# A change to a kernel

A Trainium2 kernel in raw Bass. Each change is traced through the code before it is run; then its result is given, and at the end why.

## The inputs

From the reference program:

~~~python
kernel_name = 'mk_flamingo_gated_d1_seqx_r8_376c1c'
~~~

The reference program's inputs, by name, type and shape:

~~~text
x: float32 [4, 256, 256]
ctx_512: float32 [4, 256, 64]
g_xattn: float32 [1]
g_ffn: float32 [1]
L0_xattn_Wq: float32 [2048, 256]
L0_xattn_w_kc_q: float32 [16, 128, 192]
L0_xattn_w_kc_kv: float32 [16, 128, 64]
L0_xattn_W_qr: float32 [16, 192, 64]
L0_xattn_W_kr: float32 [16, 64, 64]
L0_xattn_Wo: float32 [256, 2048]
L0_ffn_in_gamma: float32 [256]
L0_ffn_in_beta: float32 [256]
L0_ffn_agg_w: float32 [256, 256]
L0_ffn_agg_b: float32 [256]
L0_ffn_pn_gamma: float32 [256]
L0_ffn_pn_beta: float32 [256]
L0_ffn_d1_w: float32 [256, 1024]
L0_ffn_d1_b: float32 [1024]
L0_ffn_d2_w: float32 [1024, 256]
L0_ffn_d2_b: float32 [256]
L0_ffn_bc_w: float32 [256, 256]
L0_ffn_bc_b: float32 [256]
L0_ffn_gate_w: float32 [256, 256]
L0_ffn_gate_b: float32 [256]
L0_ffn_out_gamma: float32 [256]
L0_ffn_out_beta: float32 [256]
~~~

## The kernel

This version passes the check below. Parts that the changes do not touch are left out, as marked.

~~~python
from contextlib import ExitStack
import concourse.bass as bass
from concourse import mybir
F32 = mybir.dt.float32
F32R = mybir.dt.float32r
BF16 = mybir.dt.bfloat16
ALU = mybir.AluOpType
ACT = mybir.ActivationFunctionType
AX = mybir.AxisListType
P = 128
NB, S, D = 4, 256, 256
H, K, DC, DCQ, R = 16, 128, 64, 192, 64
HID = 1024
STEPS = 4
NU = NB * S // P
KB = D // P
LB = S // P
HG = 4
NG = H // HG
JQ = DCQ // 2
HB = HID // P
EPS_BLOCK, EPS_FFN = 1e-5, 1e-6
PROBS_BUFS = 3
OUT_BUFS = 3
# ... lines 25 to 30 stand in the diff
    "kv_rope": -6.85, "g_tanh": 0.89, ("wkrT", 0): -3.4, ("wkrT", 1): -3.45, ("kvT", 0): -2.4, ("kvT", 1): -1.66,
    ("vecT", 0): 1.76,
}
# ... lines 34 to 39 left out
FIRST_PAIR = {
    "x_stats": -23.23, "x_norm": -2.53, "xT": -0.19,
}
PAIR = {
# ... lines 44 to 50 stand in the diff
    "st": 0.04, "pv": 1.37, ("ctxT", 0): 4.31, ("ctxT", 1): 5.15, "out": 5.95, "y_norm": 6.3, "yT": 6.66,
    "gate": 7.56,
}
# ... lines 54 to 64 left out
MOVED = {
# ... lines 66 to 78 left out
    ("woT", 6): 0.14, ("xT", 0): -0.27, ("xT", 1): -0.08, ("xT", 3): 0.05, ("x_norm", 2): -0.02,
    ("x_norm", 5): 0.34, ("x_norm", 6): -0.28, ("x_norm", 7): -0.03, ("x_stats", 0): -1.05, ("x_stats", 1): 0.0,
    ("x_stats", 2): -0.07, ("x_stats", 5): 0.06, ("x_stats", 7): 0.13, ("yT", 0): 0.27, ("yT", 1): 0.03,
# ... lines 82 to 97 stand in the diff
        at.append((tick + MOVED.get(entry[:2], 0), len(at), entry))
    for i in range(2):
        put(ONCE["wkrT", i], "wkrT", i)
    put(ONCE["kv_rope"], "kv_rope")
# ... lines 102 to 113 left out
    for U in range(NU // 2):
        start, pair = (UNIT_START[2 * U], PAIR) if U else (0, FIRST_PAIR)
        for u in (2 * U, 2 * U + 1):
            put(start + pair["x_stats"], "x_stats", u)
            put(start + pair["x_norm"], "x_norm", u)
        put(start + pair["xT"], "xT", U)
        for g in range(NG):
            put(start + g * GQ_PITCH + PAIR["gq"] if U else FOLD_A_START[g] + FOLD_A["gq"], "gq", U, g)
# ... lines 122 to 128 stand in the diff
        after, pitch = (AFTER_LAST, LAST_PITCH) if u == NU - 1 else (AFTER, 1)
        for g in range(NG):
            put(start + g * pitch, "st", u, g, 0)
# ... lines 132 to 160 left out
def gated_cross_attention_ffn(nc, t, out):
    plan = make_plan()
    place, turn = {}, {}
# ... lines 164 to 174 left out
    with ExitStack() as ctx:
        def sb(name, shape, dt=F32, stack=ctx):
            return stack.enter_context(nc.sbuf_tensor(name, shape, dt))
        def sem(name):
            return ctx.enter_context(nc.semaphore(name))
        ps = ctx.enter_context(nc.psum_tensor("ps", [P, 8, 512], F32))
        consts = sb("consts", [P, P + 2 * LB * DC])
        ident = consts[:, 0:P]
        rope_cos = consts[:, P:P + LB * DC].rearrange("p (l d) -> p l d", l=LB)
        rope_sin = consts[:, P + LB * DC:P + 2 * LB * DC].rearrange("p (l d) -> p l d", l=LB)
        kv1 = sb("kv1", [P, NB, LB, DC + 1])
        kv_hi2 = sb("kv_hi2", [P, NB, S], F32R)
        kv_lo = sb("kv_lo", [P, NB, S], F32R)
        x = sb("x", [P, NU, D])
        xn = sb("xn", [P, 2, D])
# ... lines 190 to 206 left out
        out_beta = sb("out_beta", [P, D])
        g_raw = sb("g_raw", [P, 2])
        g_tanh = sb("g_tanh", [P, 2])
# ... lines 210 to 212 left out
        rstd = sb("rstd", [P, jobs])
# ... lines 214 to 216 left out
        prob_sum_inv = sb("prob_sum_inv", [P, HG])
        yT = sb("yT", [P, KB, P])
        last_rows = sb("last_rows", [NB, D])
# ... lines 220 to 222 left out
        thoughtT = sb("thoughtT", [P, KB, NB])
# ... lines 224 to 226 left out
        hid_in = sb("hid_in", [P, HB, NB])
        hid = sb("hid", [P, HB, NB])
        hid_rest = sb("hid_rest", [P, HB, NB])
# ... lines 230 to 237 stand in the diff
        wkr = sb("wkr", [P, H // 2, R], F32, stage)
        wkrT = sb("wkrT", [R, H * DC], F32, stage)
        wqr = sb("wqr", [JQ, H, 2, R], F32, stage)
# ... lines 241 to 244 left out
        AT = sb("AT", [P, 2, HG // 2, D], F32, stage)
        wq = sb("wq", [P, H, D], F32, stage)
        wo = sb("wo", [P, KB, H * K], F32, stage)
# ... lines 248 to 263 stand in the diff
        full = [sem(f"full{i}") for i in range(8)]
        free = [sem(f"free{i}") for i in range(8)]
        hi_done = sem("hi_done")
        ident_in, rope_in, ctx_in, row_pick_in = sem("ident_in"), sem("rope_in"), sem("ctx_in"), sem("row_pick_in")
        x_in = [sem(f"x_in{i}") for i in range(3)]
        wkr_in = sem("wkr_in")
        wqr_in = [sem(f"wqr_in{g}") for g in range(NG)]
        wkcq_in = [sem(f"wkcq_in{i}") for i in range(2 * NG)]
        wq_in = [sem(f"wq_in{g}") for g in range(NG)]
        wo_in = [sem(f"wo_in{i}") for i in range(2)]
        wkckv_in = sem("wkckv_in")
        vec_in, g_in, small_in = sem("vec_in"), sem("g_in"), sem("small_in")
        gate_w_in, agg_w_in, bc_w_in = sem("gate_w_in"), sem("agg_w_in"), sem("bc_w_in")
        d1_in, d2_in = sem("d1_in"), sem("d2_in")
        w_parts_made = sem("w_parts_made")
        kv_dup_in = sem("kv_dup_in")
# ... lines 280 to 286 stand in the diff
        q_hi_cleared = sem("q_hi_cleared")
        g_tanh_made = sem("g_tanh_made")
        out_scaled = sem("out_scaled")
        stats_made = sem("stats_made")
        rstd_made = sem("rstd_made")
        x_normed, y_normed, c_normed = sem("x_normed"), sem("y_normed"), sem("c_normed")
        gated = sem("gated")
        hid_in_made = sem("hid_in_made")
        gelu_made = sem("gelu_made")
        beta_added = sem("beta_added")
        fin_made = sem("fin_made")
        dve_chain, pool_chain = sem("dve_chain"), sem("pool_chain")
        def bank(e):
            return ps[:, place[e], :]
        def claim(pe, e):
            if turn[e]:
                pe.wait_ge(free[place[e]], turn[e])
        def filled(eng, e):
# ... lines 305 to 314 stand in the diff
                for i in range(2):
                    two = slice(HG * g + 2 * i, HG * g + 2 * i + 2)
                    sp.dma_start(wkcq[:, two, :], t["L0_xattn_w_kc_q"].rearrange("h k q -> k h q")[:, two, :]
# ... lines 318 to 321 left out
                if g == 0:
                    sp.dma_start(wkr[:, :, :], t["L0_xattn_W_kr"].rearrange("(g two) d r -> (two d) g r", two=2)
                                 ).then_inc(wkr_in, 16)
# ... lines 325 to 335 stand in the diff
                             ).then_inc(wo_in[i], 16)
                if i == 0:
                    sp.dma_start(wkckv[:, :, :], t["L0_xattn_w_kc_kv"].rearrange("h k d -> k h d")
                                 ).then_inc(wkckv_in, 16)
            sp.dma_start(g_raw[:, 0:1], t["g_xattn"].partition_broadcast(P)).then_inc(g_in, 16)
            sp.dma_start(g_raw[:, 1:2], t["g_ffn"].partition_broadcast(P)).then_inc(g_in, 16)
            for i in range(2):
# ... lines 343 to 349 stand in the diff
            sp.dma_start(agg_b[:, :], t["L0_ffn_agg_b"].partition_broadcast(NB)).then_inc(small_in, 16)
            sp.dma_start(d2_b[:, :], t["L0_ffn_d2_b"].partition_broadcast(NB)).then_inc(small_in, 16)
# ... lines 352 to 355 left out
            sp.dma_start(vec_rows[8:16, :], t["L0_ffn_d1_b"].rearrange("(b p) -> b p", p=P)).then_inc(vec_in, 16)
            sp.dma_start(gate_w[:, :, :], t["L0_ffn_gate_w"].rearrange("(b p) n -> p b n", p=P)
# ... lines 358 to 364 stand in the diff
                    filled(sp, ("foldB", NG - 1))
                    sp.dma_start(w_rest[:, :].rearrange("p (b n) -> p b n", b=KB),
                                 t["L0_ffn_d1_w"].rearrange("(b p) n -> p b n", p=P)).then_inc(d1_in, 16)
                    sp.dma_start(row_pick[:, :, :], t["row_pick"]).then_inc(row_pick_in, 16)
# ... lines 369 to 372 left out
                if e[0] == "q_hi_load":
                    u = e[1]
                    sp.wait_ge(hi_done, split_n[("gq", u // 2, NG - 1)])
# ... lines 376 to 401 stand in the diff
        def _(pool):
            chained = [0]
            def link(ins):
                chained[0] += 1
                ins.then_inc(pool_chain, 1)
# ... lines 407 to 413 stand in the diff
                    pool.wait_ge(rope_in, 16)
                    pool.wait_ge(ctx_in, 16)
                    half = DC // 2
                    for b in range(NB):
# ... lines 418 to 423 left out
                        pool.tensor_tensor(kv, kv, rope_t[:, :, :], ALU.add).then_inc(kv_made, 1)
                        pool.wait_ge(kv_made, b + 1)
                if e[0] in STATS:
                    n = job[e]
                    rows = NB if e[0] == "c_stats" else P
# ... lines 429 to 433 left out
                if e[0] == "w_parts":
                    _, i, c = e
                    pool.wait_ge(d2_in if i else d1_in, 16)
                    cols = slice(c * KB * HID // W_CHUNKS, (c + 1) * KB * HID // W_CHUNKS)
# ... lines 438 to 443 left out
                if e == ("out", 0):
                    pool.wait_ge(g_tanh_made, 1)
                    pool.wait_ge(small_in, 16 * 6)
                    pool.tensor_scalar(out_gamma[:, :], out_gamma[:, :], g_tanh[:, 1:2], None, ALU.mult
# ... lines 448 to 454 stand in the diff
                name = e[0]
                if name == "g_tanh":
                    act.wait_ge(g_in, 32)
                    act.activation(g_tanh[:, :], g_raw[:, :], ACT.Tanh).then_inc(g_tanh_made, 1)
                if name == "kvT":
                    filled(act, e)
                    bs = slice(2 * e[1], 2 * e[1] + 2)
                    act.activation(kv_hi2[0:64, bs, :].rearrange("p b l -> p (b l)"), bank(e)[0:64, :], ACT.Copy
                                   ).then_inc(hi_done, 1)
                if name == "xT":
                    filled(act, e)
                    act.activation(xT_hi[:, :, :].rearrange("p k q -> p (k q)"), bank(e), ACT.Copy
                                   ).then_inc(hi_done, 1)
                if name == "wkrT":
                    filled(act, e)
                    act.activation(wkrT[:, 512 * e[1]:512 * e[1] + 512], bank(e)[0:R, :], ACT.Copy
                                   ).then_inc(free[place[e]], 1)
                if name == "wkcqT" and e[2] == 0:
                    filled(act, e)
                    act.activation(wkcqT[:, e[1] % 2, 0:2].rearrange("p h j k -> p (h j k)"), bank(e)[0:JQ, :],
                                   ACT.Copy).then_inc(free[place[e]], 1)
                if name == "qk":
                    filled(act, e)
                    act.activation(qk[:, e[1] % 2, :], bank(e)[:, 0:HG * DC], ACT.Copy).then_inc(free[place[e]], 1)
                if name == "foldAT":
                    filled(act, e)
                    act.activation(AT[:, e[1] % 2].rearrange("p g m -> p (g m)"), bank(e), ACT.Copy
                                   ).then_inc(free[place[e]], 1)
                if name == "foldA":
                    filled(act, e)
                    cols = slice(HG * DC * e[1], HG * DC * (e[1] + 1))
                    act.activation(A_hi[:, :, cols], bank(e).rearrange("p (k n) -> p k n", k=KB), ACT.Copy
                                   ).then_inc(hi_done, 1)
                if name == "woT" and e[1] % 2 == 0:
                    filled(act, e)
                    act.activation(woT[:, e[1] % 4].rearrange("p h m -> p (h m)"), bank(e), ACT.Copy
                                   ).then_inc(free[place[e]], 1)
                if name == "foldB":
                    filled(act, e)
                    act.activation(B_hi[:, 2 * e[1]:2 * e[1] + 2, :].rearrange("p g m -> p (g m)"), bank(e), ACT.Copy
# ... lines 495 to 505 stand in the diff
                                   ).then_inc(free[place[e]], 1)
                if name == "st":
                    _, u, g, lb = e
                    n = u * NG + g
                    if n >= PROBS_BUFS:
                        m = n - PROBS_BUFS
                        filled(act, ("pv", m // NG, m % NG))
                    filled(act, e)
# ... lines 514 to 521 stand in the diff
                                   ).then_inc(free[place[e]], 1)
                if name == "gate":
                    u = e[1]
                    taken(act, e)
                    act.activation(gt[:, u, :], gt[:, u, :], ACT.Tanh, scale=0.5).then_inc(gated, 1)
                if name == "up":
                    act.wait_ge(hid_in_made, e[1] + 1)
# ... lines 529 to 535 stand in the diff
            chained = [0]
            def link(ins):
                chained[0] += 1
                ins.then_inc(dve_chain, 1)
                dve.wait_ge(dve_chain, chained[0])
            def stats(rows, src, e):
                if stats_n[e] > 1:
                    dve.wait_ge(stats_made, stats_n[e] - 1)
                link(dve.bn_stats(bn6[0:rows, 0, :], src))
                dve.bn_aggr(mean_var[0:rows, job[e], :], bn6[0:rows, 0, :]).then_inc(stats_made, 1)
            def normalise(rows, dst, src, e):
                n = job[e]
                dve.wait_ge(rstd_made, stats_n[e])
                return dve.tensor_scalar(dst, src, mean_var[0:rows, n, 0:1], rstd[0:rows, n:n + 1], ALU.subtract,
                                         ALU.mult)
# ... lines 551 to 555 left out
            link(dve.memset(kv_lo[64:P, :, :].bitcast(F32), 0.0))
            dve.memset(kv_lo[64:65, :, :].bitcast(F32), 1.0).then_inc(ones_row, 1)
            for e in plan:
# ... lines 559 to 570 stand in the diff
                    dve.tensor_tensor(kv_lo[0:64, bs, :].rearrange("p b l -> p (b l)"), bank(e)[0:64, :],
                                      kv_hi2[0:64, bs, :].rearrange("p b l -> p (b l)").bitcast(F32), ALU.subtract
                                      ).then_inc(free[place[e]], 1)
                if name == "xT":
                    dve.wait_ge(hi_done, split_n[e])
                    dve.tensor_tensor(xT_lo[:, :, :].rearrange("p k q -> p (k q)"), bank(e),
                                      xT_hi[:, :, :].rearrange("p k q -> p (k q)").bitcast(F32), ALU.subtract
                                      ).then_inc(free[place[e]], 1)
                if name == "wkcqT" and e[2] == 1:
                    filled(dve, e)
                    dve.tensor_copy(wkcqT[:, e[1] % 2, 2:4].rearrange("p h j k -> p (h j k)"), bank(e)[0:JQ, :]
                                    ).then_inc(free[place[e]], 1)
                if name == "qrT":
                    filled(dve, e)
                    dve.tensor_copy(qrT[:, e[1] % 2, :], bank(e)[0:R, :]).then_inc(free[place[e]], 1)
                if name == "foldA":
                    dve.wait_ge(hi_done, split_n[e])
                    cols = slice(HG * DC * e[1], HG * DC * (e[1] + 1))
                    dve.tensor_tensor(A_lo[:, :, cols], bank(e).rearrange("p (k n) -> p k n", k=KB),
                                      A_hi[:, :, cols].bitcast(F32), ALU.subtract).then_inc(free[place[e]], 1)
                if name == "woT" and e[1] % 2 == 1:
                    filled(dve, e)
                    dve.tensor_copy(woT[:, e[1] % 4].rearrange("p h m -> p (h m)"), bank(e)
                                    ).then_inc(free[place[e]], 1)
                if name == "foldB":
                    dve.wait_ge(hi_done, split_n[e])
                    gs = slice(2 * e[1], 2 * e[1] + 2)
                    dve.tensor_tensor(B_lo[:, gs, :].rearrange("p g m -> p (g m)"), bank(e),
                                      B_hi[:, gs, :].rearrange("p g m -> p (g m)").bitcast(F32), ALU.subtract
                                      ).then_inc(free[place[e]], 1)
                if name == "vecT":
                    filled(dve, e)
# ... lines 603 to 614 stand in the diff
                    dve.reduce_max(row_max[:, s % 2, 2 * j:2 * j + 2], bank(e).rearrange("p (h l) -> p h l", h=2), AX.X
                                   ).then_inc(free[place[e]], 1)
                if name == "pv":
                    _, u, g = e
                    if (u, g) != (0, 0):
                        taken(dve, ("pv", u, g - 1) if g else ("pv", u - 1, NG - 1))
# ... lines 621 to 651 stand in the diff
                    filled(dve, e)
                    dve.tensor_tensor(gt[:, e[1], :], bank(e)[:, 0:D], gate_b[:, :], ALU.add
# ... lines 654 to 661 stand in the diff
                    normalise(NB, thought_norm[:, :], (last_rows if k == 0 else thought)[:, :], ("c_stats", k)
                              ).then_inc(c_normed, 1)
                    if k:
                        link(dve.tensor_tensor(thought_bias[:, :], thought[:, :], d2_b[:, :], ALU.add))
                if name == "thoughtT":
                    k = e[1]
                    filled(dve, e)
                    cols = bank(e)[:, 0:KB * NB].rearrange("p (k b) -> p k b", k=KB)
                    if k == STEPS + 1:
                        dve.tensor_copy(thoughtT[:, :, :], cols).then_inc(free[place[e]], 1)
                    else:
# ... lines 673 to 676 left out
                        ins.then_inc(free[place[e]], 1)
# ... lines 678 to 681 left out
                if name == "agg":
                    filled(dve, e)
                    dve.tensor_tensor(thought[:, :], bank(e)[0:NB, 0:D], agg_b[:, :], ALU.add
                                      ).then_inc(free[place[e]], 1)
                    taken(dve, e)
                if name == "up":
                    filled(dve, e)
                    parts = bank(e)[:, 0:HB * PARTS * NB].rearrange("p (j i b) -> p j b i", j=HB, i=PARTS)
                    dve.tensor_reduce(hid_sum[:, :, :], parts, AX.X, ALU.add).then_inc(free[place[e]], 1)
# ... lines 691 to 694 left out
                if name == "down":
# ... lines 696 to 699 left out
                    dve.tensor_reduce(down_sumT[:, :, :], parts, AX.X, ALU.add).then_inc(free[place[e]], 1)
                if name == "downT":
                    filled(dve, e)
                    dve.tensor_tensor(thought[:, :], bank(e)[0:NB, 0:D], thought_bias[:, :], ALU.add
                                      ).then_inc(free[place[e]], 1)
                    taken(dve, e)
                if name == "bc":
                    filled(dve, e)
                    link(dve.tensor_tensor(bc4[:, :], bank(e)[0:NB, 0:D], bc_b[:, :], ALU.add))
                    dve.tensor_scalar(bc4[:, :], bc4[:, :], 0.5, None, ALU.mult).then_inc(free[place[e]], 1)
                if name == "f_pre":
# ... lines 711 to 725 stand in the diff
                    u, n = e[1], f_norm_n[e]
                    if n > OUT_BUFS:
                        dve.wait_ge(stored[(n - 1) % OUT_BUFS], 16 * ((n - 1) // OUT_BUFS))
                    f, i = fin[:, (n - 1) % OUT_BUFS, :], job[("f_pre", u)]
                    dve.wait_ge(stats_made, stats_n[("f_pre", u)])
                    link(dve.scalar_tensor_tensor(f, fin_in[:, u % 2, :], mean_var[:, i, 0:1], out_gamma[:, :],
# ... lines 732 to 738 stand in the diff
            def split_product(dst, a_hi, a_lo, b_hi, b_lo, first, last):
                pe.matmul(dst, a_hi, b_lo, start=first, stop=False)
                pe.matmul(dst, a_hi, b_hi, start=False, stop=False)
                return pe.matmul(dst, a_lo, b_hi, start=False, stop=last)
            for e in plan:
                name = e[0]
                done = full[place[e]] if e in place else None
                if e in place:
                    claim(pe, e)
                if name == "kvT":
                    pe.wait_ge(kv_made, 2 * e[1] + 2)
                    for i in range(2 * LB):
                        b, lb = 2 * e[1] + i // LB, i % LB
                        ins = pe.transpose(bank(e)[0:DC, i * P:(i + 1) * P], kv1[:, b, lb, 0:DC], ident)
                    ins.then_inc(done, 1)
                if name == "xT":
                    U = e[1]
                    pe.wait_ge(x_normed, 2 * U + 2)
# ... lines 757 to 760 left out
                    ins.then_inc(done, 1)
                if name == "wkrT":
# ... lines 763 to 765 left out
                    ins.then_inc(done, 1)
                if name == "wkcqT":
                    _, g, i = e
# ... lines 769 to 775 left out
                    ins.then_inc(done, 1)
# ... lines 777 to 797 left out
                if name == "foldAT":
# ... lines 799 to 805 left out
                    ins.then_inc(done, 1)
                if name == "foldA":
# ... lines 808 to 813 left out
                    ins.then_inc(done, 1)
                if name == "woT":
# ... lines 816 to 822 left out
                    ins.then_inc(done, 1)
                if name == "foldB":
# ... lines 825 to 832 left out
                    ins.then_inc(done, 1)
                if name == "vecT":
                    pe.wait_ge(vec_in, 16 * 5)
                    pe.transpose(bank(e)[:, 0:16], vec_rows[:, :], ident[0:16, 0:16]).then_inc(done, 1)
                if name == "gq":
                    _, U, j = e
# ... lines 839 to 846 left out
                    ins.then_inc(done, 1)
                if name == "smax":
                    _, s, j = e
                    if j == 0 and s == 0:
# ... lines 851 to 883 stand in the diff
                    taken(pe, ("st", u, g, LB - 1))
                    taken(pe, ("st", u, g, 0))
                    for hh in range(HG):
                        for lb in range(LB):
# ... lines 888 to 910 stand in the diff
                    ins.then_inc(done, 1)
                if name == "yT":
                    u = e[1]
                    pe.wait_ge(y_normed, y_norm_n[("y_norm", u)])
# ... lines 915 to 917 left out
                    ins.then_inc(done, 1)
                if name == "gate":
# ... lines 920 to 925 left out
                    ins.then_inc(done, 1)
                if name == "thoughtT":
                    k = e[1]
                    src = thought_norm if k <= STEPS else thought
# ... lines 930 to 938 left out
                    ins.then_inc(done, 1)
                if name in ("agg", "bc"):
# ... lines 941 to 946 left out
                    ins.then_inc(done, 1)
                if name == "up":
# ... lines 949 to 957 left out
                    ins.then_inc(done, 1)
                if name == "down":
# ... lines 960 to 968 left out
                    ins.then_inc(done, 1)
                if name == "downT":
                    taken(pe, ("down", e[1]))
                    for kb in range(KB):
                        ins = pe.transpose(bank(e)[0:NB, kb * P:(kb + 1) * P], down_sumT[:, kb, :], ident)
                    ins.then_inc(done, 1)
# ... lines 975 to 981 stand in the diff
_INS = ["x", "ctx_512", "g_xattn", "g_ffn", "L0_xattn_Wq", "L0_xattn_w_kc_q", "L0_xattn_w_kc_kv", "L0_xattn_W_qr",
        "L0_xattn_W_kr", "L0_xattn_Wo", "L0_ffn_in_gamma", "L0_ffn_in_beta", "L0_ffn_agg_w", "L0_ffn_agg_b",
        "L0_ffn_pn_gamma", "L0_ffn_pn_beta", "L0_ffn_d1_w", "L0_ffn_d1_b", "L0_ffn_d2_w", "L0_ffn_d2_b",
        "L0_ffn_bc_w", "L0_ffn_bc_b", "L0_ffn_gate_w", "L0_ffn_gate_b", "L0_ffn_out_gamma", "L0_ffn_out_beta"]
def shape_constants():
# ... lines 987 to 991 left out
    cos = np.repeat(np.cos(angle), 2, axis=-1).astype(f)
    sin[:, :DC // 2] *= f(-1.0)
    def by_partition(table):
# ... lines 995 to 1000 stand in the diff
    import concourse.bacc as bacc
    from concourse.bass_utils import run_bass_kernel_spmd
# ... lines 1003 to 1012 left out
~~~

## The check

Each version is built for the chip and then run in the instruction-level simulator with its race detector on. The run must end, and the outputs must be finite and agree with the reference within bounds. A version can fail by a data race, a semaphore race, a deadlock, NaN or inf, wrong values, a read of memory that it has not written, or a refusal by the build. The simulator fills memory that was never written with NaN and refuses most reads of bytes that still belong to an earlier tile. The race detector takes semaphore waits and drains, with what follows from them, as order. Queue order serves between TensorE's matmuls and transposes, except in the row-tile case below; on another engine it does not order a compute instruction's write after an earlier compute instruction's read, whatever the distance. It also counts as data races, when nothing orders them, two engines on one PSUM bank and 32-partition quadrant, reads included; two matmuls from different row tiles of one tiling mode into one bank and quadrant; and two Pool instructions in which different Q7 cores both read or both write the same 16 partitions, the cores being counted from each operand's start partition. A wait on an engine's compute instruction covers its earlier compute instructions. Most reads of SBUF or PSUM bytes last written under another tensor's name are refused, padding included.

## Change 1, to the kernel above

~~~diff
--- before.py
+++ after.py
@@ -25,6 +25,8 @@
 Y_BUFS = 2
 W_CHUNKS = 8
 PARTS = 3
+QB = P // NB
+SLAB = (1, 0, 2, 3)
 UNIT_START = (0.23, 3.95, 7.94, 11.93, 15.85, 19.98, 24.02, 27.94)
 FOLD_A_START, FOLD_B_START = (0.36, 1.47, 1.99, 3.0), (-1.46, 0.47, 1.35, 3.28)
 ONCE = {
@@ -44,7 +46,7 @@
     "x_stats": -8.31, "x_norm": -6.76, "xT": -3.9, "gq": -3.26,
 }
 GQ_PITCH = 1.1
-SMAX_FIRST_PAIR, SMAX = (1.4, 1.41), (1.56, 1.92)
+SMAX_FIRST_PAIR, SMAX = (2.1, 2.2), (1.56, 1.92)
 Q_HI_LOAD, SHIFT_T = 5.16, 5.43
 SCORE_LAG = 7.0
 AFTER = {
@@ -82,16 +84,24 @@
     ("yT", 3): -0.04, ("yT", 5): 0.74, ("yT", 6): 0.28, ("y_norm", 1): 0.01, ("y_norm", 2): 0.01,
     ("y_norm", 3): -0.08, ("y_norm", 4): 0.15, ("y_norm", 6): -0.21, ("y_stats", 0): 0.13, ("y_stats", 1): 0.1,
 }
-def batch_of(u):
-    return u % NB
-def row_block_of(u):
-    return 1 - u // NB
+def mixed(u):
+    return u < NU // 2
+def x_tile(u):
+    return SLAB[u] if mixed(u) else u
+def first_row(u):
+    if not mixed(u):
+        return 0
+    return S - 2 * QB * (1 + u // 2) + QB * (SLAB[u] % 2)
+def kv_batch(u, g):
+    return g if mixed(u) else u - NU // 2
+def smax_order(u):
+    return (0, 2, 4, 6, 1, 3, 5, 7) if mixed(u) else (0, 2, 1, 3, 4, 6, 5, 7)
 def thought_pieces():
     pieces = [[("c_stats", 0)], [("c_norm", 0), ("thoughtT", 0)], [("agg", 0), ("c_stats", 1)]]
     for k in range(STEPS):
         pieces += [[("c_norm", k + 1), ("thoughtT", k + 1)], [("up", k)], [("down", k)]]
         pieces += [[("downT", k)] + ([("c_stats", k + 2)] if k + 1 < STEPS else [])]
-    return pieces + [[("thoughtT", STEPS + 1)], [("bc", 0)], [("bc_rows", 0), ("bc_rows", 1)]]
+    return pieces + [[("thoughtT", STEPS + 1)], [("bc", 0)], [("bc_rows", 0), ("bc_rows", 1), ("bc_rows", 2)]]
 def make_plan():
     at = []
     def put(tick, *entry):
@@ -122,7 +132,7 @@
     for u in range(NU):
         for g in range(NG):
             for i in range(2):
-                put(UNIT_START[u] + g + (SMAX if u > 1 else SMAX_FIRST_PAIR)[i], "smax", u, 2 * g + i)
+                put(UNIT_START[u] + g + (SMAX if u > 1 else SMAX_FIRST_PAIR)[i], "smax", u, smax_order(u)[2 * g + i])
         put(UNIT_START[u] + Q_HI_LOAD, "q_hi_load", u)
         put(UNIT_START[u] + SHIFT_T, "shiftT", u)
         start = UNIT_START[u] + SCORE_LAG
@@ -230,8 +240,8 @@
         hid_parts = sb("hid_parts", [P, HB, PARTS * NB], BF16)
         down_sumT = sb("down_sumT", [P, KB, NB])
         bc4 = sb("bc4", [NB, D])
-        q_split = [sb("q_split0", [P, H, 2 * P], F32R)]
-        q_hi = sb("q_hi", [P, 2, H, P], F32R)
+        q_split = [sb("q_split0", [P, 2 * H * P], F32R)]
+        q_hi = sb("q_hi", [P, 2, H * P], F32R)
         stage = ExitStack()
         ctxt = sb("ctxt", [P, NB, LB, DC], F32, stage)
         rope_t = sb("rope_t", [P, LB, DC], F32, stage)
@@ -248,16 +258,16 @@
         wkckv = sb("wkckv", [P, H, DC], F32, stage)
         woT = sb("woT", [P, 4, 2, D], F32, stage)
         stage.close()
-        q_split.append(sb("q_split1", [P, H, 2 * P], F32R))
+        q_split.append(sb("q_split1", [P, 2 * H * P], F32R))
         probs = sb("probs", [P, PROBS_BUFS, LB, HG * P])
         ctxn = sb("ctxn", [P, H * DC])
         ctxT_hi = sb("ctxT_hi", [P, H // 2, P], F32R)
         ctxT_lo = sb("ctxT_lo", [P, H // 2, P], F32R)
         gt = sb("gt", [P, NU, D])
-        bc_all = sb("bc_all", [P, NB, D])
+        bc_all = sb("bc_all", [P, NB + 1, D])
         fin = sb("fin", [P, OUT_BUFS, D])
         fin_in = sb("fin_in", [P, 2, D])
-        row_pick = sb("row_pick", [NB, NB, P])
+        row_pick = sb("row_pick", [NB, NB + 1, P])
         w_rest = sb("w_rest", [P, KB * HID])
         d1_parts = sb("d1_parts", [P, PARTS, KB, HID], BF16)
         d2_parts = sb("d2_parts", [P, PARTS, HB, D], BF16)
@@ -280,7 +290,7 @@
         thought_parts_made, hid_parts_made = sem("thought_parts_made"), sem("hid_parts_made")
         q_hi_in = [sem(f"q_hi_in{i}") for i in range(2)]
         shift_in = [sem(f"shift_in{i}") for i in range(2)]
-        last_in = [sem(f"last_in{b}") for b in range(NB)]
+        last_in = sem("last_in")
         stored = [sem(f"stored{i}") for i in range(OUT_BUFS)]
         kv_made = sem("kv_made")
         ones_row = sem("ones_row")
@@ -305,10 +315,36 @@
             eng.wait_ge(full[place[e]], turn[e] + 1)
         def taken(eng, e):
             eng.wait_ge(free[place[e]], turn[e] + 1)
+        def q_part(U, j, odd, rows):
+            n = 2 * NB if mixed(2 * U) else 2
+            view = q_split[U % 2][rows, :].rearrange("p (n a two k i q) -> p a two k i n q", n=n, a=2, two=2, k=2, i=2)
+            return view[:, j // 2, odd, j % 2]
+        def q_from(e, rows):
+            n = 2 * NB if mixed(2 * e[1]) else 2
+            return bank(e)[rows, :].rearrange("p (i n q) -> p i n q", i=2, n=n)
+        def q_rows(u, odd, rows):
+            n = NB if mixed(u) else 1
+            cols = q_split[u // 2 % 2][rows, u % 2 * H * P:(u % 2 + 1) * H * P]
+            return cols.rearrange("p (n two q) -> p n two q", n=2 * n, two=2)[:, :, odd, :]
+        def ctx_cols(tile, e):
+            _, u, half = e
+            if not mixed(u):
+                return tile[:, 4 * half:4 * half + 4, :].rearrange("p g q -> p (g q)")
+            pair = tile[:, :, 2 * QB * half:2 * QB * (half + 1)]
+            return pair.rearrange("p g (b q) -> p b g q", b=2)
+        def ctx_from(e):
+            if not mixed(e[1]):
+                return bank(e)
+            return bank(e).rearrange("p (b g q) -> p b g q", b=2, g=H // 2)
+        lower, upper = slice(0, 64), slice(64, 128)
         block = ctx.enter_context(nc.Block())
         @block.sync
         def _(sp):
-            x_rows = t["x"].rearrange("b (q p) d -> q p b d", p=P)
+            def load_slabs(U):
+                rows = slice(S - 2 * QB * (U + 1), S - 2 * QB * U)
+                src = t["x"][:, rows, :].rearrange("b (s q) d -> b q s d", s=2)
+                for b in range(NB):
+                    sp.dma_start(x[QB * b:QB * (b + 1), 2 * U:2 * U + 2, :], src[b]).then_inc(x_in[U], 16)
             sp.dma_start(ident, t["consts"][:, 0:P]).then_inc(ident_in, 16)
             for g in range(NG):
                 hs = slice(HG * g, HG * (g + 1))
@@ -325,11 +361,11 @@
                 sp.dma_start(wq[:, hs, :], t["L0_xattn_Wq"].rearrange("(h k) m -> k h m", k=K)[:, hs, :]
                              ).then_inc(wq_in[g], 16)
                 if g == 0:
-                    sp.dma_start(x[:, 0:2, :], x_rows[1][:, 0:2, :]).then_inc(x_in[0], 16)
+                    load_slabs(0)
                     sp.dma_start(consts[:, P:], t["consts"][:, P:]).then_inc(rope_in, 16)
                     sp.dma_start(ctxt[:, :, :, :], t["ctx_512"].rearrange("b (l p) d -> p b l d", p=P)
                                  ).then_inc(ctx_in, 16)
-            sp.dma_start(x[:, 2:4, :], x_rows[1][:, 2:4, :]).then_inc(x_in[1], 16)
+            load_slabs(1)
             for i in range(2):
                 cols = slice(i * H * K // 2, (i + 1) * H * K // 2)
                 sp.dma_start(wo[:, :, cols], t["L0_xattn_Wo"].rearrange("(b p) n -> p b n", p=P)[:, :, cols]
@@ -343,7 +379,7 @@
                 sp.wait_ge(hi_done, split_n[("kvT", i)])
                 sp.dma_start(kv_hi2[64:128, 2 * i:2 * i + 2, :].bitcast(F32),
                              kv_hi2[0:64, 2 * i:2 * i + 2, :].bitcast(F32)).then_inc(kv_dup_in, 16)
-            sp.dma_start(x[:, NB:NU, :], x_rows[0]).then_inc(x_in[2], 16)
+            sp.dma_start(x[:, NB:NU, :], t["x"][:, 0:P, :].rearrange("b p d -> p b d")).then_inc(x_in[2], 16)
             sp.dma_start(out_gamma[:, :], t["L0_ffn_out_gamma"].partition_broadcast(P)).then_inc(small_in, 16)
             sp.dma_start(out_beta[:, :], t["L0_ffn_out_beta"].partition_broadcast(P)).then_inc(small_in, 16)
             sp.dma_start(gate_b[:, :], t["L0_ffn_gate_b"].partition_broadcast(P)).then_inc(small_in, 16)
@@ -358,7 +394,6 @@
                          ).then_inc(gate_w_in, 16)
             sp.dma_start(agg_w[:, :, :], t["L0_ffn_agg_w"].rearrange("(b p) n -> p b n", p=P)).then_inc(agg_w_in, 16)
             sp.dma_start(bc_w[:, :, :], t["L0_ffn_bc_w"].rearrange("(b p) n -> p b n", p=P)).then_inc(bc_w_in, 16)
-            out_rows = out.rearrange("b (q p) d -> q p b d", p=P)
             for e in plan:
                 if e == ("st", 0, 0, 0):
                     filled(sp, ("foldA", NG - 1))
@@ -376,26 +411,26 @@
                     if u >= 2:
                         filled(sp, ("st", u - 2, NG - 1, 1))
                     for odd in range(2):
-                        src = q_split[u // 2 % 2][64 * odd:64 * odd + 64, :, u % 2 * P:u % 2 * P + P]
-                        src = src.rearrange("p (g two) q -> p g two q", two=2)[:, :, odd, :]
-                        dst = q_hi[0:64, u % 2, :, :].rearrange("p (g two) q -> p g two q", two=2)[:, :, odd, :]
-                        sp.dma_start(dst.bitcast(F32), src.bitcast(F32)).then_inc(q_hi_in[u % 2], 16)
+                        src = q_rows(u, odd, slice(64 * odd, 64 * odd + 64))
+                        dst = q_hi[0:64, u % 2, :].rearrange("p (n two q) -> p n two q", two=2, n=src.shape[1])
+                        sp.dma_start(dst[:, :, odd, :].bitcast(F32), src.bitcast(F32)).then_inc(q_hi_in[u % 2], 16)
                 if e[0] == "shiftT":
                     s = e[1]
                     taken(sp, e)
                     if s == 0:
                         sp.wait_ge(q_hi_cleared, 1)
-                    sp.dma_start(q_hi[64:65, s % 2, :, :].bitcast(F32),
+                    sp.dma_start(q_hi[64:65, s % 2, :].bitcast(F32),
                                  shift[:, s % 2, :].bitcast(F32)
                                  ).then_inc(shift_in[s % 2], 16)
-                if e[0] == "y_norm" and e[1] < NB:
+                if e == ("y_norm", 0):
                     sp.wait_ge(y_normed, y_norm_n[e])
-                    sp.dma_start(last_rows[e[1]:e[1] + 1, :], y[P - 1:P, e[1] % Y_BUFS, :]).then_inc(last_in[e[1]], 16)
+                    sp.dma_start(last_rows[:, :], y[QB - 1:P:QB, 0, :]).then_inc(last_in, 16)
                 if e[0] == "f_norm":
                     u, n = e[1], f_norm_n[e]
                     sp.wait_ge(fin_made, n)
-                    sp.dma_start(out_rows[row_block_of(u)][:, batch_of(u), :], fin[:, (n - 1) % OUT_BUFS, :]
-                                 ).then_inc(stored[(n - 1) % OUT_BUFS], 16)
+                    rows = slice(first_row(u), first_row(u) + (QB if mixed(u) else P))
+                    dst = out[:, rows, :] if mixed(u) else out[kv_batch(u, 0), rows, :]
+                    sp.dma_start(dst, fin[:, (n - 1) % OUT_BUFS, :]).then_inc(stored[(n - 1) % OUT_BUFS], 16)
             for i in range(OUT_BUFS):
                 sp.wait_ge(stored[i], 16 * len(range(i, NU, OUT_BUFS)))
         @block.gpsimd
@@ -407,7 +442,7 @@
                 pool.wait_ge(pool_chain, chained[0])
             link(pool.memset(minus_half[:, :], -0.5))
             link(pool.memset(kv1[:, :, :, DC:DC + 1], 1.0))
-            pool.memset(q_hi[64:P, :, :, :].bitcast(F32), 0.0).then_inc(q_hi_cleared, 1)
+            pool.memset(q_hi[64:P, :, :].bitcast(F32), 0.0).then_inc(q_hi_cleared, 1)
             pool.wait_ge(q_hi_cleared, 1)
             for e in plan:
                 if e[0] == "kv_rope":
@@ -448,7 +483,8 @@
                                        ).then_inc(out_scaled, 1)
                     link(pool.tensor_scalar(out_beta[:, :], out_beta[:, :], g_tanh[:, 1:2], None, ALU.mult))
                 if e[0] == "f_pre":
-                    pool.tensor_tensor(x[:, e[1], :], x[:, e[1], :], out_beta[:, :], ALU.add).then_inc(beta_added, 1)
+                    xu = x[:, x_tile(e[1]), :]
+                    pool.tensor_tensor(xu, xu, out_beta[:, :], ALU.add).then_inc(beta_added, 1)
         @block.scalar
         def _(act):
             for e in plan:
@@ -495,11 +531,9 @@
                                    ).then_inc(hi_done, 1)
                 if name == "gq":
                     _, U, j = e
-                    dst = q_split[U % 2][:, HG * j:HG * j + HG, :].rearrange("p (g two) q -> p g two q", two=2)
-                    src = bank(e).rearrange("p (g q) -> p g q", g=2)
-                    filled(act, e)
-                    act.activation(dst[0:64, :, 0, :], src[0:64], ACT.Copy)
-                    act.activation(dst[64:128, :, 1, :], src[64:128], ACT.Copy).then_inc(hi_done, 1)
+                    filled(act, e)
+                    act.activation(q_part(U, j, 0, lower), q_from(e, lower), ACT.Copy)
+                    act.activation(q_part(U, j, 1, upper), q_from(e, upper), ACT.Copy).then_inc(hi_done, 1)
                 if name == "shiftT":
                     filled(act, e)
                     act.activation(shift[:, e[1] % 2, :], bank(e)[0:H, 0:P], ACT.Copy, scale=-1.0
@@ -514,8 +548,7 @@
                     act.activation(probs[:, n % PROBS_BUFS, lb, :], bank(e), ACT.Exp).then_inc(free[place[e]], 1)
                 if name == "ctxT":
                     filled(act, e)
-                    act.activation(ctxT_hi[:, 4 * e[2]:4 * e[2] + 4, :].rearrange("p g q -> p (g q)"), bank(e),
-                                   ACT.Copy).then_inc(hi_done, 1)
+                    act.activation(ctx_cols(ctxT_hi, e), ctx_from(e), ACT.Copy).then_inc(hi_done, 1)
                 if name == "yT":
                     filled(act, e)
                     act.activation(yT[:, :, :].rearrange("p k q -> p (k q)"), bank(e)[:, 0:KB * P], ACT.Copy
@@ -529,7 +562,8 @@
                     act.activation(hid[:, :, :], hid_in[:, :, :], ACT.Gelu).then_inc(gelu_made, 1)
                 if name == "bc_rows":
                     filled(act, e)
-                    act.activation(bc_all[:, 2 * e[1]:2 * e[1] + 2, :].rearrange("p b d -> p (b d)"), bank(e),
+                    bs = slice(2 * e[1], min(2 * e[1] + 2, NB + 1))
+                    act.activation(bc_all[:, bs, :].rearrange("p b d -> p (b d)"), bank(e)[:, 0:D * (bs.stop - bs.start)],
                                    ACT.Copy).then_inc(free[place[e]], 1)
         @block.vector
         def _(dve):
@@ -559,12 +593,14 @@
                 name = e[0]
                 if name == "x_stats":
                     u = e[1]
-                    if u % NB % 2 == 0:
-                        dve.wait_ge(x_in[min(u // 2, 2)], 16)
-                    stats(P, x[:, u, :], e)
+                    if u in (0, 2):
+                        dve.wait_ge(x_in[u // 2], 16 * NB)
+                    if u == NB:
+                        dve.wait_ge(x_in[2], 16)
+                    stats(P, x[:, x_tile(u), :], e)
                 if name == "x_norm":
                     u = e[1]
-                    normalise(P, xn[:, u % 2, :], x[:, u, :], ("x_stats", u)).then_inc(x_normed, 1)
+                    normalise(P, xn[:, u % 2, :], x[:, x_tile(u), :], ("x_stats", u)).then_inc(x_normed, 1)
                 if name == "kvT":
                     dve.wait_ge(hi_done, split_n[e])
                     bs = slice(2 * e[1], 2 * e[1] + 2)
@@ -603,12 +639,11 @@
                     dve.tensor_copy(vecs[:, :], bank(e)[:, 0:16]).then_inc(free[place[e]], 1)
                 if name == "gq":
                     _, U, j = e
-                    dst = q_split[U % 2][:, HG * j:HG * j + HG, :].rearrange("p (g two) q -> p g two q", two=2)
-                    src = bank(e).rearrange("p (g q) -> p g q", g=2)
                     dve.wait_ge(hi_done, split_n[e])
-                    dve.tensor_tensor(dst[64:128, :, 0, :], src[0:64], dst[0:64, :, 0, :].bitcast(F32), ALU.subtract)
-                    dve.tensor_tensor(dst[0:64, :, 1, :], src[64:128], dst[64:128, :, 1, :].bitcast(F32), ALU.subtract
-                                      ).then_inc(free[place[e]], 1)
+                    dve.tensor_tensor(q_part(U, j, 0, upper), q_from(e, lower), q_part(U, j, 0, lower).bitcast(F32),
+                                      ALU.subtract)
+                    dve.tensor_tensor(q_part(U, j, 1, lower), q_from(e, upper), q_part(U, j, 1, upper).bitcast(F32),
+                                      ALU.subtract).then_inc(free[place[e]], 1)
                 if name == "smax":
                     _, s, j = e
                     filled(dve, e)
@@ -621,31 +656,31 @@
                     filled(dve, e)
                     r = bank(e)[:, 0:HG * (DC + 1)].rearrange("p (h d) -> p h d", h=HG)
                     link(dve.reciprocal(prob_sum_inv[:, :].unsqueeze(2), r[:, :, DC:DC + 1]))
-                    dve.tensor_tensor(ctxn[:, HG * DC * g:HG * DC * (g + 1)].rearrange("p (h d) -> p h d", h=HG),
-                                      r[:, :, 0:DC], prob_sum_inv[:, :].unsqueeze(2).to_broadcast([P, HG, DC]),
+                    dst = ctxn[:, HG * DC * g:HG * DC * (g + 1)].rearrange("p (h d) -> p h d", h=HG)
+                    if not mixed(u):
+                        dst = ctxn[:, :].rearrange("p (a k two d) -> p a two k d", a=2, two=2, k=HG)[:, g // 2, g % 2]
+                    dve.tensor_tensor(dst, r[:, :, 0:DC], prob_sum_inv[:, :].unsqueeze(2).to_broadcast([P, HG, DC]),
                                       ALU.mult).then_inc(free[place[e]], 1)
                 if name == "ctxT":
-                    gs = slice(4 * e[2], 4 * e[2] + 4)
                     dve.wait_ge(hi_done, split_n[e])
-                    dve.tensor_tensor(ctxT_lo[:, gs, :].rearrange("p g q -> p (g q)"), bank(e),
-                                      ctxT_hi[:, gs, :].rearrange("p g q -> p (g q)").bitcast(F32), ALU.subtract
-                                      ).then_inc(free[place[e]], 1)
+                    dve.tensor_tensor(ctx_cols(ctxT_lo, e), ctx_from(e), ctx_cols(ctxT_hi, e).bitcast(F32),
+                                      ALU.subtract).then_inc(free[place[e]], 1)
                 if name == "out":
                     u = e[1]
                     if u == 0:
                         dve.wait_ge(g_tanh_made, 1)
                     filled(dve, e)
-                    ins = dve.scalar_tensor_tensor(x[:, u, :], bank(e)[:, 0:D], g_tanh[:, 0:1], x[:, u, :], ALU.mult,
-                                                   ALU.add)
+                    xu = x[:, x_tile(u), :]
+                    ins = dve.scalar_tensor_tensor(xu, bank(e)[:, 0:D], g_tanh[:, 0:1], xu, ALU.mult, ALU.add)
                     ins.then_inc(free[place[e]], 1)
                     taken(dve, e)
                 if name == "y_stats":
-                    stats(P, x[:, e[1], :], e)
+                    stats(P, x[:, x_tile(e[1]), :], e)
                 if name == "y_norm":
                     u = e[1]
-                    if Y_BUFS <= u < NB + Y_BUFS:
-                        dve.wait_ge(last_in[u - Y_BUFS], 16)
-                    normalise(P, y[:, u % Y_BUFS, :], x[:, u, :], ("y_stats", u)).then_inc(y_normed, 1)
+                    if u == Y_BUFS:
+                        dve.wait_ge(last_in, 16)
+                    normalise(P, y[:, u % Y_BUFS, :], x[:, x_tile(u), :], ("y_stats", u)).then_inc(y_normed, 1)
                 if name == "gate":
                     if e[1] == 0:
                         dve.wait_ge(small_in, 16 * 6)
@@ -654,8 +689,7 @@
                                       ).then_inc(free[place[e]], 1)
                 if name == "c_stats":
                     if e[1] == 0:
-                        for b in range(NB):
-                            dve.wait_ge(last_in[b], 16)
+                        dve.wait_ge(last_in, 16)
                     stats(NB, (last_rows if e[1] == 0 else thought)[:, :], e)
                 if name == "c_norm":
                     k = e[1]
@@ -711,15 +745,15 @@
                     u = e[1]
                     if u >= 2:
                         dve.wait_ge(fin_made, u - 1)
-                    normalise(P, fin_in[:, u % 2, :], x[:, u, :], ("y_stats", u)).then_inc(dve_chain, 1)
+                    normalise(P, fin_in[:, u % 2, :], x[:, x_tile(u), :], ("y_stats", u)).then_inc(dve_chain, 1)
                     chained[0] += 1
                     dve.wait_ge(gated, u + 1)
                     if u == 0:
                         dve.wait_ge(out_scaled, 1)
-                        for i in range(2):
+                        for i in range(3):
                             taken(dve, ("bc_rows", i))
-                    link(dve.scalar_tensor_tensor(gt[:, u, :], gt[:, u, :], 1.0, bc_all[:, batch_of(u), :], ALU.add,
-                                                  ALU.mult))
+                    bc = bc_all[:, NB if mixed(u) else kv_batch(u, 0), :]
+                    link(dve.scalar_tensor_tensor(gt[:, u, :], gt[:, u, :], 1.0, bc, ALU.add, ALU.mult))
                     link(dve.tensor_tensor(fin_in[:, u % 2, :], fin_in[:, u % 2, :], gt[:, u, :], ALU.add))
                     stats(P, fin_in[:, u % 2, :], e)
                 if name == "f_norm":
@@ -732,7 +766,7 @@
                                                   ALU.subtract, ALU.mult))
                     dve.wait_ge(rstd_made, stats_n[("f_pre", u)])
                     dve.wait_ge(beta_added, u + 1)
-                    dve.scalar_tensor_tensor(f, f, rstd[:, i:i + 1], x[:, u, :], ALU.mult, ALU.add
+                    dve.scalar_tensor_tensor(f, f, rstd[:, i:i + 1], x[:, x_tile(u), :], ALU.mult, ALU.add
                                              ).then_inc(fin_made, 1)
         @block.tensor
         def _(pe):
@@ -851,33 +885,35 @@
                         taken(pe, ("kvT", 0))
                         taken(pe, ("kvT", 1))
                         pe.wait_ge(kv_dup_in, 32)
-                    if s % 2 == 0 and j % 2 == 0:
-                        taken(pe, ("gq", s // 2, j // 2))
+                    if s % 2 == 0 and mixed(s) and j < 2:
+                        taken(pe, ("gq", s // 2, 2 * j))
+                        taken(pe, ("gq", s // 2, 2 * j + 1))
+                    if s % 2 == 0 and not mixed(s) and j % 4 < 2:
+                        taken(pe, ("gq", s // 2, 2 * (j // 4) + j % 2))
                     for i in range(2):
-                        ins = pe.matmul(bank(e)[:, i * S:(i + 1) * S],
-                                        q_split[s // 2 % 2][:, 2 * j + i, s % 2 * P:s % 2 * P + P],
-                                        kv_hi2[:, batch_of(s), :], start=True, stop=True)
+                        c = (s % 2 * H + 2 * j + i) * P
+                        ins = pe.matmul(bank(e)[:, i * S:(i + 1) * S], q_split[s // 2 % 2][:, c:c + P],
+                                        kv_hi2[:, kv_batch(s, j // 2), :], start=True, stop=True)
                     ins.then_inc(done, 1)
                 if name == "shiftT":
                     s = e[1]
-                    taken(pe, ("smax", s, 6))
-                    taken(pe, ("smax", s, 7))
+                    taken(pe, ("smax", s, smax_order(s)[6]))
+                    taken(pe, ("smax", s, smax_order(s)[7]))
                     pe.transpose(bank(e)[0:H, 0:P], row_max[:, s % 2, :], ident).then_inc(done, 1)
                 if name == "st":
                     _, u, g, lb = e
                     U = u // 2
-                    q = slice(u % 2 * P, u % 2 * P + P)
-                    hs = slice(HG * g, HG * (g + 1))
+                    q = slice((u % 2 * NG + g) * HG * P, (u % 2 * NG + g + 1) * HG * P)
+                    b, ls = kv_batch(u, g), slice(lb * P, (lb + 1) * P)
                     if g == 0 and lb == 0:
                         pe.wait_ge(q_hi_in[u % 2], 32 * (u // 2 + 1))
                         pe.wait_ge(shift_in[u % 2], 16 * (u // 2 + 1))
                         if u == 0:
                             pe.wait_ge(ones_row, 1)
-                    dst = bank(e).rearrange("p (h q) -> p h q", h=HG)
-                    pe.matmul(dst, kv_lo[:, batch_of(u), lb * P:(lb + 1) * P], q_hi[:, u % 2, hs, :],
+                    pe.matmul(bank(e), kv_lo[:, b, ls], q_hi[:, u % 2, g * HG * P:(g + 1) * HG * P],
                               start=True, stop=False)
-                    pe.matmul(dst, kv_hi2[:, batch_of(u), lb * P:(lb + 1) * P], q_split[U % 2][:, hs, q],
-                              start=False, stop=True).then_inc(done, 1)
+                    pe.matmul(bank(e), kv_hi2[:, b, ls], q_split[U % 2][:, q], start=False, stop=True
+                              ).then_inc(done, 1)
                 if name == "pv":
                     _, u, g = e
                     n = u * NG + g
@@ -888,23 +924,32 @@
                             for q in (0, 64):
                                 ins = pe.matmul(bank(e)[q:q + 64, hh * (DC + 1):(hh + 1) * (DC + 1)],
                                                 probs[:, n % PROBS_BUFS, lb, hh * P + q:hh * P + q + 64],
-                                                kv1[:, batch_of(u), lb, :], start=(lb == 0), stop=(lb == LB - 1))
+                                                kv1[:, kv_batch(u, g), lb, :], start=(lb == 0), stop=(lb == LB - 1))
                     ins.then_inc(done, 1)
                 if name == "ctxT":
                     _, u, half = e
                     taken(pe, ("pv", u, 2 * half))
                     taken(pe, ("pv", u, 2 * half + 1))
-                    for i in range(4):
-                        c = (4 * half + i) * P
-                        ins = pe.transpose(bank(e)[:, i * P:(i + 1) * P], ctxn[:, c:c + P], ident)
+                    if mixed(u):
+                        for n in range(2 * HG):
+                            row, c = 64 * (n % 2), n // 2 * P
+                            h = 2 * half * HG + n
+                            ins = pe.matmul(bank(e)[row:row + 64, c:c + P], ctxn[:, h * DC:(h + 1) * DC], ident,
+                                            start=True, stop=True)
+                    else:
+                        for i in range(4):
+                            c = (4 * half + i) * P
+                            ins = pe.transpose(bank(e)[:, i * P:(i + 1) * P], ctxn[:, c:c + P], ident)
                     ins.then_inc(done, 1)
                 if name == "out":
                     u = e[1]
                     if u == 0:
                         for i in range(NG):
                             taken(pe, ("foldB", i))
+                    if mixed(u):
+                        taken(pe, ("ctxT", u, 1))
                     for i in range(H // 2):
-                        if i % 4 == 0:
+                        if i == 0 or i == 4 and not mixed(u):
                             taken(pe, ("ctxT", u, i // 4))
                         ins = split_product(bank(e)[:, 0:D], ctxT_hi[:, i, :], ctxT_lo[:, i, :], B_hi[:, i, :],
                                             B_lo[:, i, :], i == 0, i == H // 2 - 1)
@@ -975,7 +1020,7 @@
                 if name == "bc_rows":
                     taken(pe, ("bc", 0))
                     pe.wait_ge(row_pick_in, 16)
-                    for i in range(2):
+                    for i in range(2 if e[1] < 2 else 1):
                         ins = pe.matmul(bank(e)[:, i * D:(i + 1) * D], row_pick[:, 2 * e[1] + i, :], bc4[:, :],
                                         start=True, stop=True)
                     ins.then_inc(done, 1)
@@ -995,6 +1040,7 @@
         return table.reshape(LB, P, DC).transpose(1, 0, 2).reshape(P, LB * DC)
     consts = np.concatenate([np.eye(P, dtype=f), by_partition(cos), by_partition(sin)], axis=1)
     row_pick = np.repeat(np.eye(NB, dtype=f)[:, :, None], P, axis=2)
+    row_pick = np.concatenate([row_pick, np.repeat(np.eye(NB, dtype=f), QB, axis=1)[:, None, :]], axis=1)
     return {"consts": np.ascontiguousarray(consts), "row_pick": np.ascontiguousarray(row_pick)}
 def kernel(**inputs):
     import numpy as np
~~~

### Trace

1. The hunks in order.
 - Constants: QB = 32, SLAB, later first-pair smax ticks. `batch_of`/`row_block_of` become `mixed`, `x_tile`, `first_row`, `kv_batch`, `smax_order`; `bc_rows` gains piece 2.
 - Plan: smax entries are permuted by `smax_order`.
 - Buffers: q_split and q_hi are flat; bc_all and row_pick get NB+1 rows; last_in is one semaphore.
 - Helpers: q_part, q_from, q_rows, ctx_cols, ctx_from, load_slabs.
 - SP: x loads, q_hi_load, shiftT store, last_rows, output store.
 - Pool: the q_hi clear and f_pre through x_tile.
 - ACT: gq, ctxT, bc_rows.
 - DVE: x_stats, x_norm, gq, pv, ctxT, out, y_*, c_stats, f_pre, f_norm.
 - PE: smax, shiftT, st, pv, ctxT, out, bc_rows.
 - Host: row_pick.

2. Row geometry. For u=0, `first_row` gives 256-64+32·(1)=224; u=1 gives 192; u=2 gives 256-128+0=128; u=3 gives 160. load_slabs(0) covers rows 192..255 with s=0 being 192 in x tile 0 and s=1 being 224 in tile 1. Unit 0 uses x_tile 1, rows 224. Unit 1 uses tile 0, rows 192. load_slabs(1) covers 128..191 in tiles 2 and 3; units 2 and 3 agree. Units 4..7 hold rows 0..127 of batch u-4. All rows are covered once.

3. x_in counts. Each load_slabs issues four DMAs on x_in[U], so 64 in all; `dve.wait_ge(x_in[u // 2], 16 * NB)` asks 64. u==4 asks 16 on x_in[2]. Does any unseen earlier wait on x_in exist? Only x_stats reads x first. Source src[b] is [q=32, s=2, d]; destination is [32,2,256]. Shapes agree.

4. The last row. In unit 0, partition QB·b+q is batch b, row 224+q, so row 255 is partition 32b+31. `y[QB - 1:P:QB, 0, :]` takes 31, 63, 95, 127: four rows, into last_rows[4,256], 16 increments. This is a DMA with a partition step of 32 on dim 0; the skill's exact-one-row rule is for compute engines, and a DMA takes partitions from dim 0. y slot 0 is rewritten at u=2, which waits last_in ≥16. Slot 1 at u=3: its PE readers are the yT transposes; did the earlier code rely on last_in for anything else? y_norm u=2 must follow yT(0)'s PE read of y. Earlier only last_in[u-2] was printed as well, and the y_norm line shown held nothing else for the PE read. What orders y_norm(u) after yT(u-2)? The DVE `gate` for u-2 waits filled, a PE completion covering yT, if it precedes y_norm(u) in the plan. y_norm(1) at 6.3 and gate at 7.56 per unit of about 4 ticks: gate(u-2) precedes y_norm(u). That closes slot reuse. Before the change, units ≥6 had no last_in wait either, so the order rests on gate.

5. gq layout. q_split[U%2] is 2·16·128=4096 columns. Mixed: n=8, so the view is n=8,a=2,two=2,k=2,i=2,q with q=4096/128=32. Hence column = n·512 + a·256 + two·128 + k·64 + i·32 + q, and n = unit-local·4+batch. Head index is (a,?,...): q_part(U,j,odd) takes a=j//2, two=odd, k=j%2, leaving i,n,q. gq(U,j) holds heads 4j+2i+odd: the bank has two head groups i, upper 64 partitions odd. Bank columns i·256+n·32+q, where the 256 q's are unit-local·128+batch·32+q, if xT has the two units side by side. n=8 matches. For column block c=(s%2·16+2j+i)·128: the smax chunk index m=2j+i in 0..15; m//4 is batch, m%4 = a·2+two. Within 128 rows: (k,i,q). So partition = k·64+i·32+q, chunk = (batch,a,two). Every chunk has one parity, as the hi/lo halves require.

6. Non-mixed: n=2, q=4096/32=128. column = n·2048+a·1024+two·512+k·256+i·128+q. Unit n, chunk m = a·8+two·4+k·2+i. Head = 4(2a+k)+2i+two. q_rows(u, odd): n=1, view n=2,two=2, q=2048/4=512: blocks a,two. Correct. Mixed n=4: view n=8,two=2,q=128: blocks (batch,a), two. Correct. Destination q_hi has 2048 columns in the same n. For q_rows, `src.shape[1]` is 8 or 2; dst [:, :, odd, :] is [64,n,q]. Matches.

7. smax gating. Mixed: smax j computes chunks 2j, 2j+1, meaning batch j//2, a=j%2, two=0,1. It needs gq with a=j%2: j' = 2a, 2a+1, over all k. For j=0 the waits are gq 0,1; for j=1, gq 2,3. Order is 0,2,4,6,1,3,5,7: j=0 comes first, j=1 fifth. j=2,4,6 have a=0: covered by j=0. 3,5,7 have a=1: covered by 1. Odd s: after s-1. Non-mixed: chunks 2j,2j+1: a=j//4, two=(j//2)%2, k=j%2; it needs gq 2a+k = 2·(j//4)+j%2, waited when j%4<2. Order 0,2,1,3: 0 waits k=0, 2 uses k=0, 1 waits k=1, 3 uses k=1. Good.

8. Does PE's plan order block smax before its gq? U=0 gq ticks are FOLD_A_START+FOLD_A["gq"], last start 3.0; smax (0,j=1) is at 0.23+2+2.1=4.33, in order position g=2,i=0. FOLD_A["gq"] is in left-out lines; gq(0,3) tick must be below 4.33. If gq stood later in the plan, `taken` on PE would wait for gq not yet issued and hang. Previously smax j=6 needed gq 3 at 0.23+3+1.4=4.63, so gq(0,3) was known only to lie below 4.63. smax j=0 at 2.33 needs gq(0,1); earlier j=2 at 0.23+1+1.4=2.63. With start 1.47, the offset is below 1.16 from this, and below 1.63 from start 3.0. Earlier j=4 at 3.63, start 1.99, gives below 1.64; j=0 at 1.63, start 0.36, gives below 1.27. New needs: below 0.86 and below 1.33 (MOVED left unseen). The raised ticks look matched to the dependency; the deciding lines are left out. For later pairs gq at UNIT_START[2U]-3.26+1.1·g, last at +0.04; smax at +1.56: closed.

9. Does DVE order matter? smax row_max writes columns 2j..2j+1, so column = chunk m. shiftT transposes [16,128] and waits on the last two in order: smax 7th and 8th; DVE increments come in plan order on distinct banks, and a wait on the last covers earlier ones. row_max[s%2] reuse: DVE's waiting is in the left-out printed region of smax (unchanged lines); if it keyed on j==0, j=0 is still first in both orders. shift[16,128] is sent to q_hi[64:65] flat 2048 = chunk·128+partition. Correct.

10. st/pv. st(u,g): columns (u%2·4+g)·512, chunks 4g..4g+3. Mixed batch g: right. Non-mixed: chunks 4g, a=g//2, two=g%2, contents (k,i). Operands are now 512 contiguous. pv(g) hh = chunk 4g+hh; output partition is the chunk row. Non-mixed head order: g → (a,two), hh=(k,i); ctxn slot head = 8a+4k+2i+two. The view "(a k two d)" with k=HG=4: head = a·8+k'·2+two, k'=2k+i. Correct. Mixed: ctxn chunk n = 4g+hh at h·DC, rows (k,i,q).

11. ctxT mixed: half covers chunks 8·half..8·half+7, i.e. batches 2half, 2half+1. n: row 64(n%2), c=(n//2)·128; two=n%2, (b,a)=n//2. `pe.matmul` with fp32 ctxn[128,64] by ident yields [64,128] columns (k,i,q). bank column = b·256+a·128+k·64+i·32+q, = b·256 + g·32+q with g=a·4+k·2+i: head 8a+4k+2i+two = 2g+two. ctx_from "(b g q)" with g=8 gives q=32. ctx_cols: tile[:, :, 64·half:64·half+64], view p b g q. Matches [128,2,8,32].

12. Do the start flags clear other results? Each matmul has start=True, quadrants 0-1 or 2-3 by n%2; start clears bits, not data, and nothing accumulates. Column tiles differ (rows 64), both with K=128, so no row-tile conflict. Output at partition 64 is as in pv.

13. ctxT_hi reuse. Half 0 of unit u+1 writes after split... PE `out` of u reads; earlier the ACT write relied on `filled(ctxT)` of u+1, PE following out(u) in the plan. Mixed out waits ctxT half 1 before i=0; DVE increments free in order, but `taken` on half 0 is also run at i==0. Transition u=3→4 writes group columns where out(3) reads all columns: PE completion of ctxT(4,0) after out(3) covers it, as plan ticks 4.31 + next unit exceed 5.95.

14. The lone ACT hi write and DVE lo read: AP of 4 dims [p,2,8,32] fits. gq APs [64,i 2,n,q] are 4-D. DVE gq has inputs bank lower and q_split lower, output upper: input starts equal in SBUF sense, one input PSUM. Same quadrants as earlier.

15. bc_rows 2: bs=slice(4,5), columns 0..255; PE writes i=0 only, row_pick index 4. Host row_pick extra row is eye repeated 32 along axis 1: [4,1,128], concatenated axis 1 to [4,5,128]. bc row partition 32b+q picks batch b. f_pre waits on three. A bank for ("bc_rows",2) comes from left-out placement over plan entries; the pieces list feeds plan generically, so far as printed.

16. Space. bc_all +1 KiB and row_pick +512 bytes per partition; total cannot be formed. Growth is small.

17. Output store: dst [4,32,256] from fin [128,256]; shapes differ ([b,q,d] against [p,d]), total equal and order b·32+q agrees. The shift DMA likewise stores a [16,128] tile into [1,2048], as the passing version did with [1,16,128]. Unequal AP shapes: old shift DMA differed similarly in rank.

18. Weighing: layouts, counts and waits check. The riskiest access is the first-pair smax reading q_split of gq(0,1), closed by `taken(pe, ("gq", s // 2, 2 * j + 1))`; its plan tick relies on unseen FOLD_A. Bank placement for moved entries is unseen too. Forecast: passes.

Verdict before the run: it passes the check (chance of passing: 77 in 100).

### Result

The version passed the check.

## Why change 1 passed

A near version deadlocked:

~~~text
DeadlockException: Deadlock detected!
simulate(): machine quiescent with 44 timeline(s) still parked — deadlock:
  core 0 I-108: parked on SemWait { wait: SyncWait { sync_type: semaphore, id: 114, ant_name: Some("free6"), wait_mode: sem_ge_imm, wait_value: Some(8), wait_reg: None }, receive_overhead_ns: 0 }
  core 0 I-2132: parked on SemWait { wait: SyncWait { sync_type: semaphore, id: 109, ant_name: Some("free1"), wait_mode: sem_ge_imm, wait_value: Some(9), wait_reg: None }, receive_overhead_ns: 29 }
[cut]
~~~

From that version to this one:

~~~diff
--- before.py
+++ after.py
@@ -47,5 +47,5 @@
 }
 GQ_PITCH = 1.1
-SMAX_FIRST_PAIR, SMAX = (2.4, 2.6), (1.56, 1.92)
+SMAX_FIRST_PAIR, SMAX = (2.1, 2.2), (1.56, 1.92)
 Q_HI_LOAD, SHIFT_T = 5.16, 5.43
 SCORE_LAG = 7.0
~~~

The change could most easily have broken in the order of the plan. It delays the first pair's smax entries, while `SHIFT_T` stays at 5.43. At `shiftT`, PE runs `taken(pe, ("smax", s, smax_order(s)[7]))`, so every smax of that unit must already stand earlier in PE's own stream.

With `SMAX_FIRST_PAIR` at (2.1, 2.2), the last smax sits at start + 3 + 2.2 = 5.2, before 5.43. For unit 0 that is 5.43 against 5.66. The near version's 2.6 gives 5.6, or 5.83 against 5.66. PE then reaches shiftT first and waits for DVE to free a bank of a smax that PE has not issued. The seventh smax, at 5.4, still came in time.

Those entries' `MOVED` offsets, if any, are not printed. The message names neither engines nor entries. The two waits it prints, of 44 parked timelines, on `free6` and `free1` likely are PE's `taken` for the last smax and SP's `taken(sp, e)` for shiftT; which is which is open.

The deciding rule comes from the code: PE issues in plan order, so an entry must follow whatever its waits need from PE. The lower bound, gq before smax, rests on left-out `FOLD_A`; the passing run settles it in the simulator.

On a chip. No chip run of this version is shown, and a pass in the simulator leaves that open.

The trace in hindsight. The forecast was right, but the trace missed the tightest risk. Step 8 tested the later smax ticks only against gq, which must come before; its numbers recount. Step 9 noted that shiftT waits on the last two smax entries, yet never compared 5.2 with 5.43. Step 18 therefore named gq as the riskiest access. One statement is false: step 9 places a DVE wait for the reuse of row_max in left-out lines of smax, but that DVE branch is printed whole and its only wait is `filled(dve, e)`. The reuse is ordered by that wait, because PE issues shiftT of unit s before the smax entries of unit s+2.

Step 8 rested on left-out `FOLD_A` and `MOVED` lines and called the ticks "matched to the dependency" by guess. Step 9 guessed at "distinct banks", and step 15 at bank placement. The pass settles these doubts for the simulator, as well as the DMA shapes of step 17 and the space of step 16.

To carry over. When a change shifts entries in a hand-timed plan that every engine follows, compare the new tick on both sides: against what the entry waits for, and against each later entry on the same engine that waits for its result.
